# A change to a kernel

A Trainium2 kernel in raw Bass for eight cores. Each change is traced through the code before it is run; then its result is given, and at the end why.

## The inputs

From the reference program:

~~~python
kernel_name = 'mk_xattn_ffn_d2_seqx_r4_23f0f0'
~~~

The reference program's inputs, by name, type and shape, before any split over the cores:

~~~text
x: float32 [2, 1024, 256]
ctx_1024: float32 [2, 64, 256]
L0_xattn_Wq: float32 [256, 512]
L0_xattn_Wk: float32 [256, 512]
L0_xattn_Wv: float32 [256, 512]
L0_xattn_Wo: float32 [512, 256]
L0_xattn_bo: float32 [256]
L0_ffn_W1: float32 [8, 1024, 256]
L0_ffn_b1: float32 [8, 1024]
L0_ffn_W2: float32 [8, 256, 1024]
L0_ffn_b2: float32 [8, 256]
L1_xattn_Wq: float32 [256, 256]
L1_xattn_Wk: float32 [256, 256]
L1_xattn_Wv: float32 [256, 256]
L1_xattn_Wo: float32 [256, 256]
L1_ffn_gamma_x: float32 [256]
L1_ffn_gamma_slot: float32 [256]
L1_ffn_slot_embeds: float32 [8, 128, 256]
L1_ffn_w1: float32 [256, 1024]
L1_ffn_w2: float32 [1024, 256]
~~~

## The kernel

This version passes the check below. Parts that the changes do not touch are left out, as marked.

~~~python
import numpy as np
import concourse.bass as bass
from concourse import mybir
from contextlib import ExitStack
F32 = mybir.dt.float32
F32R = mybir.dt.float32r
ALU = mybir.AluOpType
ACT = mybir.ActivationFunctionType
AXX = mybir.AxisListType.X
CORES = 8
P = 128
BATCH, TOKENS, D = 2, 1024, 256
TILES = TOKENS // P
GROUPS = CORES // BATCH
GT = TOKENS // GROUPS
KT = D // P
KEYS = 64
H0, DH0 = 8, 64
WK = KEYS // GROUPS
H1, DH1 = 16, 16
PAIRS = H1 // 2
PC = 2 * DH1
INTER = 1024
OC = INTER // P
SLOTS = 1024
SM = SLOTS // P
CS = 2 * P
CHUNKS = SLOTS // CS
# ... lines 29 to 70 stand in the diff
PAIR_USERS = [(s[0][0], s[1]) for s in STEPS if s[0] == "T" or s[0] == "L" and s[1] != 3 or s[0] == "L_part" and s[2] == 0]
PAIR_OF = {u: ((n + 1) % 3) for n, u in enumerate(PAIR_USERS)}
PAIR_BEFORE = {u: PAIR_USERS[n - 3] if n >= 3 else None for n, u in enumerate(PAIR_USERS)}
PAIR_BANK = (2, 4, 6)
assert [PAIR_OF[u] for u in (("L", 0), ("L", 1), ("L", 2), ("L", 7), ("T", 6), ("T", 7))] == [1, 2, 0, 1, 2, 0]
PACK = {"ident": P, "ctx": KT * P, "pe": KT * KEYS, "mask_k": P, "mask_v": PC, "gx": KT, "gs": KT, "b1": GROUPS * OC}
def build(nc, x, packed, wq0T, wk0, wv0, wo0, bo, fw, fb2, wkv1T, wqo1T, slot, w1, w2, out):
    es = ExitStack()
    with es:
        base = 1152
        KB = 1024
        def place(name, cols, kb, dt=F32):
            return nc.alloc_sbuf_tensor_at(name, [P, cols], dt, offset=base + int(kb * KB))
        def sem(name):
            return es.enter_context(nc.semaphore(name))
# ... lines 86 to 94 left out
        xTD_hi = place("xTD_hi", KT * TOKENS, 45, F32R)
        xTD_lo = place("xTD_lo", KT * TOKENS, 53, F32R)
        a_hi = place("a_hi", GROUPS * KT * P, 61, F32R)
        a_lo = place("a_lo", GROUPS * KT * P, 65, F32R)
# ... lines 99 to 110 stand in the diff
        pT_hi = place("pT_hi", 2 * P, 210, F32R)
        pT_lo = place("pT_lo", 2 * P, 211, F32R)
        wqo_hi = place("wqo_hi", 2 * KT * D, 109, F32R)
        wqo_lo = place("wqo_lo", 2 * KT * D, 113, F32R)
        wqo_f = place("wqo_f", 2 * KT * D, 113)
        vc = place("vc", PAIRS * PC, 161)
        sig = [place(f"sig{i}", 2 * GT, 163 + 2 * i) for i in range(4)]
        q_hi = [place(f"q_hi{i}", KT * GT, kb, F32R) for i, kb in enumerate((191, 171))]
# ... lines 119 to 122 left out
        for ch, kb in zip("ABCD", (205, 207, 212, 205)):
            lnx[ch] = place(f"ln{ch}", 2 * D, kb)
        for ch, kb in zip("ABC", (175, 214, 218)):
# ... lines 126 to 132 left out
        kT0 = place("kT0", 4 * KEYS, 49)
        vB = place("vB", 2 * 4 * KEYS, 50)
        kc_hi = place("kc_hi", KT * P, 141, F32R)
        kc_lo = place("kc_lo", KT * P, 142, F32R)
# ... lines 137 to 143 stand in the diff
        diag = place("diag", GT, 164)
        part_sum = place("part_sum", 4 * GT, 166)
        e2T_hi = place("e2T_hi", SM * GT, 61, F32R)
        e2T_lo = place("e2T_lo", SM * GT, 69, F32R)
# ... lines 148 to 164 left out
        packs = {}
# ... lines 166 to 169 left out
        ident, ctx_s = packs["ident"], packs["ctx"]
        sc = {}
# ... lines 172 to 179 left out
        psum = es.enter_context(nc.psum_tensor("psum", [P, 8 * 512], F32))
        bank = [psum[:, i * 512:(i + 1) * 512] for i in range(8)]
        a_bank = (2, 3, 4, 6)
        vw_bank = (7, 6)
        y_bank = (bank[1], bank[3])
        def pair(u):
            b = 0 if u == ("L", 3) else PAIR_BANK[PAIR_OF[u]]
            return psum[:, b * 512:(b + 2) * 512]
# ... lines 188 to 194 stand in the diff
             "consts", "ones_done", "hc_ready", "k0_psum", "v0_psum", "kT0_done", "vB_done", "bo_done", "a_psum", "a_hi_done",
             "a_lo_done", "vw_psum", "vwf_done", "vw_hi_done", "vw_lo_done", "l1_psum", "kc_made", "kc_hi_done",
             "kc_lo_done", "vc_made", "wqo_hi_done", "wqo_lo_done"))
        slot_sq, slot_rs, slot_ready, gg_ready, se_psum, se_hid, se_lod = (sem(n) for n in (
            "slot_sq", "slot_rs", "slot_ready", "gg_ready", "se_psum", "se_hi_done", "se_lo_done"))
        w1_hid, w1_lod, w2_hid, w2_lod, warmed = (sem(n) for n in ("w1_hi_done", "w1_lo_done", "w2_hi_done", "w2_lo_done", "warmed"))
        xT_psum, xT_hid, xT_lod = sem("xT_psum"), sem("xT_hi_done"), sem("xT_lo_done")
        bn_done, st_ready, fl_done, ve_ready, rs_ready, ln_ready = {}, {}, sem("fl_done"), {}, {}, {}
        for ch in "ABCD":
            bn_done[ch] = sem(f"bn_done{ch}")
            st_ready[ch] = sem(f"st_ready{ch}")
            ve_ready[ch] = sem(f"ve_ready{ch}")
            rs_ready[ch] = sem(f"rs_ready{ch}")
# ... lines 208 to 217 stand in the diff
            "l_own", "top_done", "top_psum", "top_neg", "diag_done", "spread_psum", "own_shift", "own_exp", "sum_step", "sum_psum"))
        (l_psum, l_max, l_exp, l_rec, l_norm, t_psum, t_hid, t_lod, sl_psum, slT_hid, slT_lod) = (sem(n) for n in (
            "l_psum", "l_max", "l_exp", "l_rec", "l_norm", "t_psum", "t_hi_done", "t_lo_done",
            "sl_psum", "slT_hi_done", "slT_lo_done"))
        (h_psum, g_act, g_hi, g_lo, p_part, pr_hid, pr_lod, e2_hid, e2_lod, y_psum, y_rec, y_ready) = (sem(n) for n in (
# ... lines 223 to 226 left out
        def f(ap):
            return ap.bitcast(F32)
# ... lines 229 to 235 left out
            tiles = (xTD_hi, xTD_lo) if ch == "D" else (xT_hi[ch], xT_lo[ch])
            s = slice(g * GT, (g + 1) * GT) if ch == "D" else slice(0, GT)
            return [t[:, :].rearrange("p (k n) -> p k n", k=KT)[:, :, s] for t in tiles]
        def xT_bank(ch, g):
            return bank[XT_TURN[ch, g] % 2]
        def quarters(t, q):
            return t[:, q * 512:(q + 1) * 512]
        def wait_pair(eng, u):
# ... lines 244 to 246 left out
            if was[0] == "L":
                eng.wait_ge(l_own, was[1] + 1)
            else:
                eng.wait_ge(t_lod, was[1] + 1)
        block = es.enter_context(nc.Block())
        @block.sync
# ... lines 253 to 262 stand in the diff
                sp.dma_start(pack[:, :], packed).then_inc(in_pack, 16)
            def load_q0():
                sp.dma_start(wq0s[:, :], wq0T).then_inc(in_q0, 16)
            def load_b2():
                sp.wait_ge(consts, 3)
                sp.dma_start(z0[0:1, :], fb2).then_inc(in_b2, 16)
            def load_kv1():
                sp.dma_start(wkv1s[:, :], wkv1T).then_inc(in_kv1, 16)
            def load_qo():
                sp.dma_start(wqo_f[:, :], wqo1T).then_inc(in_qo, 16)
            def load_slot():
                sp.dma_start(slot_s[:, :], slot).then_inc(in_slot, 16)
            steps = {"ld_pack": load_pack, "ld_q0": load_q0, "ld_x": load_x, "ld_w": load_w, "ld_b2": load_b2, "ld_kv1": load_kv1, "ld_qo": load_qo, "ld_slot": load_slot}
            for name, *which in STEPS:
                if name in steps:
# ... lines 278 to 284 stand in the diff
            sp.dma_start(w1_f[:, :], w1).then_inc(in_ew1, 16)
            ov = out.rearrange("(t p) d -> t p d", p=P)
            for u in range(2):
                sp.wait_ge(y_ready, u + 1)
                sp.dma_start(ov[u, :, :], y[u][:, :]).then_inc(out_done, 16)
            sp.wait_ge(out_done, 32)
        @block.gpsimd
        def _(pool):
            g_ = nc.gpsimd
            g_.memset(ones[:, :], 1.0).then_inc(consts, 1)
# ... lines 295 to 333 stand in the diff
                pool.wait_ge(slot_rs, 1)
                g_.tensor_tensor(sc["rss"], sc["ss"], sc["mhalf"], ALU.pow).then_inc(slot_rs, 1)
                pool.wait_ge(slot_rs, 2)
                g_.tensor_scalar(sc["rss"], sc["rss"], float(D) ** 0.5, None, ALU.mult).then_inc(slot_rs, 1)
                pool.wait_ge(slot_rs, 3)
                for i in range(2):
                    rows = slot_s[:, i * (4 * D):(i + 1) * (4 * D)].rearrange("p (m n) -> p m n", m=4)
                    g_.tensor_tensor(rows, rows, sc["rss"][:, 4 * i:4 * i + 4].unsqueeze(2).to_broadcast([P, 4, D]), ALU.mult).then_inc(slot_ready, 1)
            def normed(ch, g):
                pool.wait_ge(xn_hid, g + 1)
                part = slice(g * 2 * D, (g + 1) * 2 * D)
                g_.tensor_tensor(xn_lo[:, part], lnx["D"][:, :], f(xn_hi[:, part]), ALU.subtract).then_inc(xn_lod, 1)
            def heads_v():
                pool.wait_ge(vw_hid, 1)
                g_.tensor_tensor(vw_lo[:, :], vw_f[:, :], f(vw_hi[:, :]), ALU.subtract).then_inc(vw_lod, 1)
            def wqo():
                pool.wait_ge(wqo_hid, 1)
                g_.tensor_tensor(wqo_lo[:, :], wqo_f[:, :], f(wqo_hi[:, :]), ALU.subtract).then_inc(wqo_lod, 1)
            def w2_(i):
                pool.wait_ge(w2_hid, i + 1)
                g_.tensor_tensor(quarters(w2_lo, i), quarters(w2_f, i), f(quarters(w2_hi, i)), ALU.subtract).then_inc(w2_lod, 1)
            def own_sum():
                pool.wait_ge(own_exp, 2)
                g_.tensor_tensor(part_sum[:, :], own_l[:, 0:4 * GT], own_l[:, 4 * GT:8 * GT], ALU.add).then_inc(sum_step, 1)
                pool.wait_ge(sum_step, 1)
# ... lines 359 to 365 stand in the diff
        @block.scalar
        def _(act):
            a_ = nc.scalar
            for dst, src, there in ((wk0s, wk0, in_k0), (wv0s, wv0, in_v0), (wo0s, wo0, in_o0)):
                act.dma_start(dst[:, :], src).then_inc(there, 16)
            act.dma_start(bo_s[:, :], bo.to_broadcast([P, D])).then_inc(in_bo, 16)
            def copy(dst, src, done):
                a_.activation(dst, src, ACT.Copy).then_inc(done, 1)
# ... lines 374 to 379 stand in the diff
            def keys():
                act.wait_ge(consts, 1)
                copy(ones_r[:, :], ones[:, :], ones_done)
                act.wait_ge(k0_psum, 1)
                copy(kT0[:, :], bank[0][:, 0:4 * KEYS], kT0_done)
            def heads_k():
# ... lines 386 to 390 left out
            def heads_v():
                act.wait_ge(vwf_done, 2)
                copy(vw_hi[:, :], vw_f[:, :], vw_hid)
            def softmax(g):
                act.wait_ge(e_in, g + 1)
                a_.activation(probs[:, :], probs[:, :], ACT.Exp, scale=DH0 ** -0.5).then_inc(e_out, 1)
            def probsT(g):
                act.wait_ge(pT_psum, g + 1)
                if g >= 1:
                    act.wait_ge(a_out, g)
                copy(pT_hi[:, :], bank[3][:, 0:2 * P], pT_hid)
            def l1_keys():
                act.wait_ge(kc_made, 1)
                copy(kc_hi[:, :], kc_f[:, :], kc_hid)
            def wqo():
                act.wait_ge(in_qo, 16)
                copy(wqo_hi[:, :], wqo_f[:, :], wqo_hid)
            def csplit(g):
                act.wait_ge(w_used, 4 * g + 4)
# ... lines 410 to 424 stand in the diff
                act.wait_ge(se_psum, q + 1)
                a_.activation(quarters(se_hi, q), bank[7], ACT.Copy, scale=sc["gg"][:, q // 2:q // 2 + 1]).then_inc(se_hid, 1)
            def query(g):
# ... lines 428 to 430 left out
                copy(q_hi[g % 2][:, :], bank[2], q_hid)
            def sig_(g, j):
# ... lines 433 to 436 left out
                a_.activation(sig[j][:, :], bank[6 + j % 2], ACT.Sigmoid, scale=DH1 ** -0.5).then_inc(s_sig, 1)
            def val(g, ct):
                act.wait_ge(o_part, 2 * g + 2)
                copy(o_hi[:, :], bank[3], o_hid)
            def normed(ch, g):
                act.wait_ge(ln_ready["D"], 2 * g + 2)
                copy(xn_hi[:, g * 2 * D:(g + 1) * 2 * D], lnx["D"][:, :], xn_hid)
            def logits(m):
# ... lines 445 to 447 left out
                a_.activation(ef[m % 3][:, :], pair(("L", m)), ACT.Exp, bias=sc["ncol"][:, m:m + 1],
                              accum_out=sc["zcol"][:, m:m + 1]).then_inc(l_exp, 1)
# ... lines 450 to 464 left out
            def w2_(i):
                act.wait_ge(in_ew2, 16)
                copy(quarters(w2_hi, i), quarters(w2_f, i), w2_hid)
            def hidden(c, j):
# ... lines 469 to 472 left out
                a_.activation(hf[j % 2][:, :], bank[4 + j % 2], ACT.Gelu).then_inc(g_act, 1)
            def expert(c, j):
                if j == 3:
                    act.wait_ge(p_part, 4 * c + 4)
                    copy(quarters(pr_hi, c), bank[0], pr_hid)
            def spread(i):
                act.wait_ge(own_shift, i + 1)
                half = own_l[:, i * 4 * GT:(i + 1) * 4 * GT]
                a_.activation(half, half, ACT.Exp).then_inc(own_exp, 1)
            def own_split(i):
                act.wait_ge(own_exp, i + 1)
# ... lines 484 to 490 stand in the diff
                if name in steps:
                    steps[name](*which)
                if (name, *which) == ("softmax", GROUPS - 1):
                    a_.activation(sc["warm"][:, 0:1], ones[:, 0:1], ACT.Sigmoid).then_inc(warmed, 1)
                if (name, *which) == ("S_out", 2):
                    a_.activation(sc["warm"][:, 1:2], ones[:, 0:1], ACT.Gelu).then_inc(warmed, 1)
        @block.vector
        def _(dve):
            v_ = nc.vector
            def low(dst, src, hi, done):
                v_.tensor_tensor(dst, src, f(hi), ALU.subtract).then_inc(done, 1)
            def stats(ch, g):
# ... lines 503 to 510 left out
            def aggr(ch, g):
# ... lines 512 to 514 left out
                for u in range(2):
                    v_.bn_aggr(sc["mv" + ch][:, 2 * u:2 * u + 2], sc["bn" + ch][:, 6 * u:6 * u + 6]).then_inc(st_ready[ch], 1)
# ... lines 517 to 520 left out
                v_.tensor_scalar(sc["floor"], var, LN_EPS, NORM_EPS ** 2 / D, ALU.add, ALU.mult).then_inc(fl_done, 1)
                dve.wait_ge(fl_done, g + 1)
                v_.tensor_tensor(sc["veD"], sc["floor"], var, ALU.max).then_inc(ve_ready["D"], 1)
            def normed(ch, g):
# ... lines 525 to 527 left out
                if g >= 1:
                    dve.wait_ge(xT_psum, XT_TURN[ch, g - 1] + 1)
                for u in range(2):
                    v_.tensor_scalar(lnx[ch][:, u * D:(u + 1) * D], xs[:, (2 * g + u) * D:(2 * g + u + 1) * D],
                                     sc["mv" + ch][:, 2 * u:2 * u + 1], sc["rs" + ch][:, u:u + 1],
# ... lines 533 to 538 stand in the diff
                v_.tensor_tensor(xg(g), xg(g), bank[b], ALU.add).then_inc(x_ready[ch], 1)
            def keys():
# ... lines 541 to 546 stand in the diff
                for par in range(2):
                    rows = slice(DH0 * par, DH0 * (par + 1))
                    v_.tensor_copy(vB[rows, :].rearrange("p (n r j) -> p n r j", r=2, j=WK)[:, :, par, :],
                                   bank[1][rows, 0:4 * KEYS].rearrange("p (n j) -> p n j", j=WK)).then_inc(vB_done, 1)
            def heads_k():
                for i in range(4):
# ... lines 553 to 555 left out
                    v_.tensor_tensor(view(a_lo), bank[a_bank[i]][:, 0:4 * KEYS].rearrange("p (h g j) -> p h g j", h=4, g=GROUPS),
                                     f(view(a_hi)), ALU.subtract).then_inc(a_lod, 1)
                dve.wait_ge(in_bo, 16)
                v_.tensor_scalar(bo_s[:, :], bo_s[:, :], 1.0 / H0, None, ALU.mult).then_inc(bo_done, 1)
            def heads_v():
# ... lines 561 to 568 left out
            def scores_max(g):
# ... lines 570 to 573 left out
            def scores(g):
# ... lines 575 to 578 left out
            def softmax_sum(g):
# ... lines 580 to 583 left out
            def softmax_rec(g):
# ... lines 585 to 588 left out
            def softmax(g):
                dve.wait_ge(rc_done, g + 1)
                v_.tensor_tensor(pv, pv, wide(sc["rc"]), ALU.mult).then_inc(p_ready, 1)
            def probsT(g):
                dve.wait_ge(pT_hid, g + 1)
                low(pT_lo[:, :], bank[3][:, 0:2 * P], pT_hi[:, :], pT_lod)
            def attend(g):
                dve.wait_ge(a_out, g + 1)
                residual("B", g, 6)
            def l1_keys():
# ... lines 599 to 605 left out
            def l1_values():
# ... lines 607 to 609 left out
            def csplit(g):
                dve.wait_ge(c_hid, g + 1)
                low(c_lo[g % 2][:, :], bank[5], c_hi[g % 2][:, :], c_lod)
            def ffn(g):
                dve.wait_ge(b_out, g + 1)
                residual("C", g, 4)
            def se_scale():
                v_.tensor_tensor(sc["gg"], packs["gx"], packs["gs"], ALU.mult).then_inc(gg_ready, 1)
            def se(q):
# ... lines 619 to 621 left out
            def query(g):
                dve.wait_ge(q_hid, g + 1)
                low(q_lo[g % 2][:, :], bank[2], q_hi[g % 2][:, :], q_lod)
            def val(g, ct):
                dve.wait_ge(o_hid, g + 1)
                low(o_lo[:, :], bank[3], o_hi[:, :], o_lod)
            def proj(g):
# ... lines 629 to 646 left out
            def hidden(c, j):
# ... lines 648 to 654 left out
            def expert(c, j):
# ... lines 656 to 658 left out
            def own_top():
                dve.wait_ge(l_own, SM)
                v_.tensor_reduce(top[:, :], own_l[:, :].rearrange("p (m n) -> p n m", m=SM), AXX, ALU.max).then_inc(top_done, 1)
            def own_topT():
# ... lines 663 to 665 left out
                for u in range(2):
                    v_.tensor_scalar(diag[:, u * P:(u + 1) * P], ident, sc["nrow"][:, u:u + 1], None, ALU.mult).then_inc(diag_done, 1)
            def spread(i):
                dve.wait_ge(spread_psum, 1)
                half = own_l[:, i * 4 * GT:(i + 1) * 4 * GT].rearrange("p (m n) -> p m n", m=4)
                v_.tensor_tensor(half, half, bank[7][:, 0:GT].unsqueeze(1).to_broadcast([P, 4, GT]), ALU.add).then_inc(own_shift, 1)
            def own_split(i):
                dve.wait_ge(e2_hid, i + 1)
                half = slice(i * 4 * GT, (i + 1) * 4 * GT)
                low(e2T_lo[:, half], own_l[:, half], e2T_hi[:, half], e2_lod)
            def own_sumT():
                dve.wait_ge(sum_psum, 1)
                v_.reciprocal(sc["rrow"], bank[6][:, 0:2]).then_inc(y_rec, 1)
            def finish():
                dve.wait_ge(y_rec, 1)
                for u in range(2):
# ... lines 682 to 688 stand in the diff
                     "own_sumT_out": own_sumT, "finish": finish}
            for name, *which in STEPS:
                if name in steps:
                    steps[name](*which)
        @block.tensor
        def _(pe_):
# ... lines 695 to 700 stand in the diff
                elif n == 1:
                    pe_.wait_ge(vB_done, 2)
                if n == 0:
                    pe_.wait_ge(kT0_done, 1)
                for k in range(KT):
                    for u in range(2):
# ... lines 707 to 712 stand in the diff
            def project_ctx(b, w, done):
                for ct in range(4):
                    for k in range(KT):
                        last = mm(bank[b][:, ct * KEYS:(ct + 1) * KEYS], w[:, k * 512 + ct * P:k * 512 + (ct + 1) * P],
                                  hcT[:, k * KEYS:(k + 1) * KEYS], start=k == 0, stop=k == KT - 1, skip_group_check=True)
                last.then_inc(done, 1)
            def warm():
                pe_.wait_ge(consts, 1)
                for _ in range(WARM_UP):
                    mm(bank[7][:, 0:P], ones[:, :], ones[:, :], start=True, stop=True, skip_group_check=True)
            def keys():
# ... lines 724 to 726 left out
            def values():
                pe_.wait_ge(in_v0, 16)
                project_ctx(1, wv0s, v0_psum)
            def heads_k():
                pe_.wait_ge(in_q0, 16)
                pe_.wait_ge(kT0_done, 1)
                for k in range(KT):
                    for h in range(H0):
                        par, i = h % 2, h // 2
                        rows = slice(DH0 * par, DH0 * (par + 1))
# ... lines 737 to 739 left out
            def heads_v():
                pe_.wait_ge(vB_done, 2)
                pe_.wait_ge(in_o0, 16)
                for g in range(GROUPS):
                    if g == 2:
                        pe_.wait_ge(a_lod, 4)
                    for ct in range(4):
                        rows, b = slice(PC * ct, PC * (ct + 1)), (ct * GROUPS + g) * 2 * WK
# ... lines 748 to 751 left out
            def l1_keys():
# ... lines 753 to 759 left out
            def l1_values():
                pe_.wait_ge(kc_made, 1)
                for k in range(KT):
                    last = mm(bank[7][:, 0:D], ctx_s[:, k * P:(k + 1) * P], wkv1s[:, (2 * k + 1) * D:(2 * k + 2) * D], start=k == 0, stop=k == KT - 1,
                              skip_group_check=True)
                last.then_inc(l1_psum, 1)
            def se(q):
# ... lines 767 to 776 left out
            def scores(g):
# ... lines 778 to 786 left out
                last.then_inc(sc_psum, 1)
            def probsT(g):
                pe_.wait_ge(p_ready, g + 1)
                if g >= 1:
                    pe_.wait_ge(pT_lod, g)
                for u in range(2):
                    last = nc.tensor.transpose(bank[3][:, u * P:(u + 1) * P], probs[:, u * P:(u + 1) * P], ident)
                last.then_inc(pT_psum, 1)
            def attend(g):
                pe_.wait_ge(pT_lod, g + 1)
                if g == 0:
                    pe_.wait_ge(vw_lod, 1)
                else:
                    pe_.wait_ge(x_ready["B"], g)
                for u in range(2):
# ... lines 802 to 820 stand in the diff
                else:
                    pe_.wait_ge(x_ready["C"], g)
                for u in range(2):
                    o = bank[4][:, u * D:(u + 1) * D]
                    for k in range(KT):
                        split3(o, tokens("B", k, u), both(c_hi[g % 2], c_lo[g % 2], k * D, D), k == 0, False)
                    mm(o, ones_r[:, :], z_lo[g % 2][:, :], start=False, stop=False, skip_group_check=True)
                    last = mm(o, ones_r[:, :], z_hi[g % 2][:, :], start=False, stop=True, skip_group_check=True)
                last.then_inc(b_out, 1)
            def query(g):
                pe_.wait_ge(xT_lod, XT_TURN["C", g] + 1)
                if g == 0:
                    pe_.wait_ge(wqo_lod, 1)
                    pe_.wait_ge(e_in, GROUPS)
# ... lines 835 to 841 left out
            def sig_(g, half):
# ... lines 843 to 849 left out
                for ct in range(KT):
                    for n, (keys, q) in enumerate(((kc_hi, q_lo), (kc_lo, q_hi), (kc_hi, q_hi))):
                        for i in range(2):
                            rows = slice(PC * (2 * half + i), PC * (2 * half + i + 1))
# ... lines 854 to 857 left out
            def val(g, ct):
# ... lines 859 to 870 left out
            def proj(g):
# ... lines 872 to 882 left out
            def L_part(m, g):
# ... lines 884 to 899 left out
            def L(m):
# ... lines 901 to 910 left out
                    last = nc.tensor.transpose(pair(("T", m))[:, t * P:(t + 1) * P], ef[m % 3][:, t * P:(t + 1) * P], ident)
# ... lines 912 to 924 left out
            def hidden(c, j):
# ... lines 926 to 938 left out
            def expert(c, j):
# ... lines 940 to 950 left out
            def own_topT():
# ... lines 952 to 956 left out
            def spread():
                pe_.wait_ge(diag_done, 2)
                mm(bank[7][:, 0:GT], ones[:, :], diag[:, :], start=True, stop=True, skip_group_check=True).then_inc(spread_psum, 1)
            def own_sumT():
# ... lines 961 to 964 left out
            def combine(c):
# ... lines 966 to 976 left out
            steps = {"warm": warm, "keys": keys, "values": values, "heads_k": heads_k, "heads_v": heads_v, "xT": xT, "l1_keys": l1_keys, "l1_values": l1_values, "se": se, "scores": scores, "probsT": probsT, "attend": attend,
# ... lines 978 to 989 left out
def kernel(**inputs):
# ... lines 991 to 1006 left out
    fw = np.stack([a["L0_ffn_W1"].reshape(CORES, P, WPARTS, 2 * D), a["L0_ffn_W2"].transpose(0, 2, 1).reshape(CORES, P, WPARTS, 2 * D)], axis=3)
    fw = c(fw.reshape(CORES, P, WPARTS, 4 * D).transpose(0, 2, 1, 3))
# ... lines 1009 to 1012 left out
    for core in range(CORES):
# ... lines 1014 to 1038 left out
~~~

## The check

Each version is built for the chip and then run in the instruction-level simulator with its race detector on. The run must end, and the outputs must be finite and agree with the reference within bounds. A version can fail by a data race, a semaphore race, a deadlock, NaN or inf, wrong values, a read of memory that it has not written, or a refusal by the build. The simulator fills memory that was never written with NaN and refuses most reads of bytes that still belong to an earlier tile.

## Change 1, to the kernel above

~~~diff
--- before.py
+++ after.py
@@ -29,42 +29,41 @@
 LN_EPS, NORM_EPS = 1e-5, 1e-12
 WARM_UP = 12
 WPARTS = 4
+WBUFS = 3
 ORDER = """
 ld_pack ld_q0 ld_x.0 ld_w.0.0 ld_x.1 ld_w.0.1 ld_w.0.2 ld_w.0.3 ld_x.2 ld_x.3 ld_b2 ld_kv1 ld_w.1.0 ld_w.1.1 ld_w.1.2 ld_w.1.3
-ld_qo ld_slot warm keys keys_out stats.A.0 aggr.A.0 rstd.A.0 values normed.A.0 fuse.0.0 ld_w.2.0 heads_k values_out stats.A.1
-aggr.A.1 heads_k_out bias.0.0 fuse.0.1 ld_w.2.1 xT.A.0 xT_out.A.0 rstd.A.1 heads_v normed.A.1 scores.0 heads_v_out
-scores_max.0 bias.0.1 fuse.0.2 ld_w.2.2 bias.0.2 scores_out.0 bias.0.3 bias_sum.0.0 bias_sum.0.1 stats.A.2 xT.A.1 fuse.0.3
-ld_w.2.3 aggr.A.2 stats.A.3 softmax.0 softmax_sum.0 xT_out.A.1 softmax_rec.0 heads_v_lo rstd.A.2 zsplit.0 l1_keys
-softmax_out.0 probsT.0 csplit.0 scores.1 probsT_out.0 wqo attend.0 fuse.1.0 ld_w.3.0 normed.A.2 scores_max.1 scores_out.1
-fuse.1.1 ld_w.3.1 attend_out.0 softmax.1 xT.A.2 aggr.A.3 bias.1.0 bias.1.1 bias.1.2 bias.1.3 stats.B.0 aggr.B.0 squares.0
-softmax_sum.1 l1_keys_out softmax_rec.1 softmax_out.1 xT_out.A.2 fuse.1.2 ld_w.3.2 squares.1 probsT.1 scores.2 rstd.A.3
-rstd.B.0 normed.B.0 probsT_out.1 xT.B.0 scores_max.2 scores_out.2 softmax.2 normed.A.3 softmax_sum.2 attend.1 fuse.1.3
-ld_w.3.3 xT_out.B.0 attend_out.1 stats.B.1 wqo_lo se_scale xT.A.3 softmax_rec.2 xT_out.A.3 ffn.0 aggr.B.1 bias_sum.1.0
-rstd.B.1 l1_values ffn_out.0 scores.3 csplit.1 softmax_out.2 stats.C.0 probsT.2 l1_values_out probsT_out.2 fuse.2.0
-scores_max.3 se.0 aggr.C.0 scores_out.3 softmax.3 normed.B.1 attend.2 rstd.C.0 normed.C.0 softmax_sum.3 xT.C.0 softmax_rec.3
-attend_out.2 xT_out.C.0 softmax_out.3 se_out.0 bias_sum.1.1 bias.2.0 xT.B.1 query.0 probsT.3 zsplit.1 xT_out.B.1 se.1 bias.2.1
-se_out.1 stats.B.2 bias.2.2 ffn.1 ffn_out.1 se.2 query_out.0 bias.2.3 bias_sum.2.0 stats.C.1 probsT_out.3 fuse.2.1 fuse.2.2
-aggr.C.1 rstd.C.1 aggr.B.2 rstd.B.2 fuse.2.3 se_out.2 normed.C.1 xT.C.1 normed.B.2 bias_sum.2.1 attend.3 xT_out.C.1 se.3
-attend_out.3 xT.B.2 query.1 csplit.2 se_out.3 bias.3.0 xT_out.B.2 sig.0.0 fuse.3.0 stats.B.3 zsplit.2 ffn.2 sig_out.0.0
-query_out.1 ffn_out.2 aggr.B.3 stats.C.2 aggr.C.2 bias.3.1 bias.3.2 bias.3.3 fuse.3.1 sig_out.0.1 sig.0.1 sig_out.0.2 fuse.3.2
-sig_out.0.3 val.0.0 rstd.C.2 normed.C.2 rstd.B.3 xT.C.2 sig.1.0 normed.B.3 xT_out.C.2 val.0.1 bias_sum.3.0 fuse.3.3 xT.B.3
-sig_out.1.0 val_out.0.1 xT_out.B.3 proj.0 proj_out.0 csplit.3 bias_sum.3.1 query.2 stats.D.0 zsplit.3 sig_out.1.1 sig.1.1
-ffn.3 sig_out.1.2 aggr.D.0 query_out.2 val.1.0 sig_out.1.3 sig.2.0 rstd.D.0 ffn_out.3 sig_out.2.0 stats.C.3 aggr.C.3 rstd.C.3
-normed.D.0 val.1.1 normed.C.3 sig_out.2.1 normed_out.D.0 val_out.1.1 sig.2.1 sig_out.2.2 sig_out.2.3 xT.C.3 xT.D.0 xT_out.C.3
-proj.1 query.3 proj_out.1 val.2.0 w2.0 xT_out.D.0 stats.D.1 w2.1 query_out.3 aggr.D.1 val.2.1 val_out.2.1 rstd.D.1 w2.2
-normed.D.1 sig.3.0 sig_out.3.0 normed_out.D.1 sig_out.3.1 proj.2 sig.3.1 sig_out.3.2 proj_out.2 sig_out.3.3 stats.D.2 aggr.D.2
-rstd.D.2 val.3.0 val.3.1 xT.D.1 val_out.3.1 xT_out.D.1 normed.D.2 normed_out.D.2 proj.3 xT.D.2 L_part.0.0 proj_out.3 stats.D.3
-L_part.1.0 aggr.D.3 L_part.0.1 rstd.D.3 xT_out.D.2 L_part.2.0 normed.D.3 normed_out.D.3 xT.D.3 L_part.1.1 xT_out.D.3
-L_part.0.2 L_part.0.3 L_part.1.2 L_part.2.1 L_part.2.2 L_part.1.3 L_out.0 L_part.2.3 T.0 L_out.1 L_out.2 L.3 T_out.0 T.1
-T_out.1 L_out.3 L.4 L_out.4 L.5 T.2 L_out.5 S.0 T_out.2 T.3 T_out.3 w1.0 w1.1 S_out.0 L.6 T.4 L_out.6 T_out.4 w1.2 w1.3 S.1
-T.5 T_out.5 L.7 S_out.1 L_out.7 T.6 own_top T_out.6 S.2 hidden.0.0 hidden_out.0.0 own_topT T.7 T_out.7 hidden.0.1
-hidden_out.0.1 hidden.0.2 hidden_out.0.2 hidden.0.3 own_topT_out S_out.2 S.3 spread w2.3 expert.0.0 expert.0.1 hidden_out.0.3
-hidden.1.0 spread_out.0 spread_out.1 hidden_out.1.0 hidden.1.1 expert.0.2 expert.0.3 hidden_out.1.1 expert_out.0.3 own_sum
-hidden.1.2 hidden_out.1.2 hidden.1.3 hidden_out.1.3 expert.1.0 expert.1.1 expert.1.2 expert.1.3 hidden.2.0 expert_out.1.3
-S_out.3 hidden_out.2.0 hidden.2.1 hidden_out.2.1 hidden.2.2 hidden_out.2.2 hidden.2.3 own_split.0 hidden_out.2.3 expert.2.0
-expert.2.1 hidden.3.0 hidden_out.3.0 expert.2.2 expert.2.3 own_split.1 hidden.3.1 hidden_out.3.1 own_sumT expert_out.2.3
-hidden.3.2 hidden_out.3.2 hidden.3.3 expert.3.0 own_sumT_out expert.3.1 expert.3.2 hidden_out.3.3 expert.3.3 combine.0
-expert_out.3.3 combine.1 combine.2 combine.3 finish
+ld_qo ld_slot warm keys bias keys_out stats.A.0 aggr.A.0 rstd.A.0 values normed.A.0 fuse.0.0 ld_w.2.0 heads_k values_out
+stats.A.1 aggr.A.1 heads_k_out fuse.0.1 ld_w.2.1 xT.A.0 xT_out.A.0 rstd.A.1 heads_v normed.A.1 scores.0 heads_v_out
+scores_max.0 fuse.0.2 ld_w.2.2 scores_out.0 stats.A.2 xT.A.1 fuse.0.3 xT.Z.0 xT_out.Z.0 ld_w.2.3 aggr.A.2 stats.A.3 softmax.0
+softmax_sum.0 xT_out.A.1 softmax_rec.0 heads_v_lo rstd.A.2 l1_keys softmax_out.0 probsT.0 csplit.0 scores.1 probsT_out.0 wqo
+attend.0 fuse.1.0 ld_w.3.0 normed.A.2 scores_max.1 scores_out.1 fuse.1.1 ld_w.3.1 attend_out.0 softmax.1 xT.A.2 aggr.A.3
+stats.B.0 aggr.B.0 squares.0 softmax_sum.1 l1_keys_out softmax_rec.1 softmax_out.1 xT_out.A.2 fuse.1.2 ld_w.3.2 squares.1
+probsT.1 scores.2 rstd.A.3 rstd.B.0 normed.B.0 probsT_out.1 xT.B.0 scores_max.2 scores_out.2 softmax.2 normed.A.3
+softmax_sum.2 attend.1 fuse.1.3 xT.Z.1 xT_out.Z.1 ld_w.3.3 xT_out.B.0 attend_out.1 stats.B.1 wqo_lo se_scale xT.A.3
+softmax_rec.2 xT_out.A.3 ffn.0 aggr.B.1 rstd.B.1 l1_values ffn_out.0 scores.3 csplit.1 softmax_out.2 stats.C.0 probsT.2
+l1_values_out probsT_out.2 fuse.2.0 scores_max.3 se.0 aggr.C.0 scores_out.3 softmax.3 normed.B.1 attend.2 rstd.C.0 normed.C.0
+softmax_sum.3 xT.C.0 softmax_rec.3 attend_out.2 xT_out.C.0 softmax_out.3 se_out.0 xT.B.1 query.0 probsT.3 xT_out.B.1 se.1
+se_out.1 stats.B.2 ffn.1 ffn_out.1 se.2 query_out.0 stats.C.1 probsT_out.3 fuse.2.1 fuse.2.2 aggr.C.1 rstd.C.1 aggr.B.2
+rstd.B.2 fuse.2.3 xT.Z.2 xT_out.Z.2 se_out.2 normed.C.1 xT.C.1 normed.B.2 attend.3 xT_out.C.1 se.3 attend_out.3 xT.B.2 query.1
+csplit.2 se_out.3 xT_out.B.2 sig.0.0 fuse.3.0 stats.B.3 ffn.2 sig_out.0.0 query_out.1 ffn_out.2 aggr.B.3 stats.C.2 aggr.C.2
+fuse.3.1 sig_out.0.1 sig.0.1 sig_out.0.2 fuse.3.2 sig_out.0.3 val.0.0 rstd.C.2 normed.C.2 rstd.B.3 xT.C.2 sig.1.0 normed.B.3
+xT_out.C.2 val.0.1 fuse.3.3 xT.Z.3 xT_out.Z.3 xT.B.3 sig_out.1.0 val_out.0.1 xT_out.B.3 proj.0 proj_out.0 csplit.3 query.2
+stats.D.0 sig_out.1.1 sig.1.1 ffn.3 sig_out.1.2 aggr.D.0 query_out.2 val.1.0 sig_out.1.3 sig.2.0 rstd.D.0 ffn_out.3
+sig_out.2.0 stats.C.3 aggr.C.3 rstd.C.3 normed.D.0 val.1.1 normed.C.3 sig_out.2.1 normed_out.D.0 val_out.1.1 sig.2.1
+sig_out.2.2 sig_out.2.3 xT.C.3 xT.D.0 xT_out.C.3 proj.1 query.3 proj_out.1 val.2.0 w2.0 xT_out.D.0 stats.D.1 w2.1 query_out.3
+aggr.D.1 val.2.1 val_out.2.1 rstd.D.1 w2.2 normed.D.1 sig.3.0 sig_out.3.0 normed_out.D.1 sig_out.3.1 proj.2 sig.3.1
+sig_out.3.2 proj_out.2 sig_out.3.3 stats.D.2 aggr.D.2 rstd.D.2 val.3.0 val.3.1 xT.D.1 val_out.3.1 xT_out.D.1 normed.D.2
+normed_out.D.2 proj.3 xT.D.2 L_part.0.0 proj_out.3 stats.D.3 L_part.1.0 aggr.D.3 L_part.0.1 rstd.D.3 xT_out.D.2 L_part.2.0
+normed.D.3 normed_out.D.3 xT.D.3 L_part.1.1 xT_out.D.3 L_part.0.2 L_part.0.3 L_part.1.2 L_part.2.1 L_part.2.2 L_part.1.3
+L_out.0 L_part.2.3 T.0 L_out.1 L_out.2 L.3 T_out.0 T.1 T_out.1 L_out.3 L.4 L_out.4 L.5 T.2 L_out.5 S.0 T_out.2 T.3 T_out.3
+w1.0 w1.1 S_out.0 L.6 T.4 L_out.6 T_out.4 w1.2 w1.3 S.1 T.5 T_out.5 L.7 S_out.1 L_out.7 T.6 own_top T_out.6 S.2 hidden.0.0
+hidden_out.0.0 own_topT T.7 T_out.7 hidden.0.1 hidden_out.0.1 hidden.0.2 hidden_out.0.2 hidden.0.3 own_topT_out S_out.2 S.3
+spread w2.3 expert.0.0 expert.0.1 hidden_out.0.3 hidden.1.0 spread_out.0 spread_out.1 hidden_out.1.0 hidden.1.1 expert.0.2
+expert.0.3 hidden_out.1.1 expert_out.0.3 own_sum hidden.1.2 hidden_out.1.2 hidden.1.3 hidden_out.1.3 expert.1.0 expert.1.1
+expert.1.2 expert.1.3 hidden.2.0 expert_out.1.3 S_out.3 hidden_out.2.0 hidden.2.1 hidden_out.2.1 hidden.2.2 hidden_out.2.2
+hidden.2.3 own_split.0 hidden_out.2.3 expert.2.0 expert.2.1 hidden.3.0 hidden_out.3.0 expert.2.2 expert.2.3 own_split.1
+hidden.3.1 hidden_out.3.1 own_sumT expert_out.2.3 hidden.3.2 hidden_out.3.2 hidden.3.3 expert.3.0 own_sumT_out expert.3.1
+expert.3.2 hidden_out.3.3 expert.3.3 combine.0 expert_out.3.3 combine.1 combine.2 combine.3 finish
 """
 STEPS = [tuple(int(part) if part.isdigit() else part for part in word.split(".")) for word in ORDER.split()]
 XT_TURN = {s[1:]: n for n, s in enumerate(s for s in STEPS if s[0] == "xT")}
@@ -99,12 +98,11 @@
         vw_hi = place("vw_hi", GROUPS * D, 69, F32R)
         vw_lo = place("vw_lo", GROUPS * D, 73, F32R)
         vw_f = place("vw_f", GROUPS * D, 73)
-        w12r = [place(f"w12r{i}", 2 * OC * D, 77 + 16 * i) for i in range(2)]
-        prod = place("prod", OC * D, 117)
+        w12r = [place(f"w12r{i}", 2 * OC * D, kb) for i, kb in enumerate((77, 93, 145)[:WBUFS])]
+        b1z = place("b1z", GROUPS * OC * PC, 117)
         c_hi = [place(f"c_hi{i}", KT * D, 125 + 4 * i, F32R) for i in range(2)]
         c_lo = [place(f"c_lo{i}", KT * D, 127 + 4 * i, F32R) for i in range(2)]
         z0 = place("z0", GROUPS * D, 133)
-        z = [place(f"z{i}", D, 199 + i) for i in range(2)]
         z_hi = [place(f"z_hi{i}", D, 201 + i, F32R) for i in range(2)]
         z_lo = [place(f"z_lo{i}", D, 203 + i, F32R) for i in range(2)]
         probs = place("probs", 2 * P, 209)
@@ -137,7 +135,7 @@
         kc_f = place("kc_f", KT * P, 142)
         hcT = place("hcT", KT * KEYS, 139)
         bo_s = place("bo_s", D, 140)
-        sq = place("sq", SM * D, 153)
+        sq = [place(f"sq{i}", 4 * D, kb) for i, kb in enumerate((179, 121))]
         slot_s = place("slot_s", SM * D, 183)
         own_l = place("own_l", SM * GT, 214)
         top = place("top", GT, 163)
@@ -188,7 +186,7 @@
         in_pack, in_k0, in_v0, in_q0, in_o0, in_bo, in_b2, in_kv1, in_qo, in_slot = (
             sem(n) for n in ("in_pack", "in_k0", "in_v0", "in_q0", "in_o0", "in_bo", "in_b2", "in_kv1", "in_qo", "in_slot"))
         in_x = [sem(f"in_x{i}") for i in range(GROUPS)]
-        in_w = [[sem(f"in_w{i}_{k}") for k in range(WPARTS)] for i in range(2)]
+        in_w = [[sem(f"in_w{i}_{k}") for k in range(WPARTS)] for i in range(WBUFS)]
         in_ew1, in_ew2, out_done = (sem(n) for n in ("in_ew1", "in_ew2", "out_done"))
         (consts, ones_done, hc_ready, k0_psum, v0_psum, kT0_done, vB_done, bo_done, a_psum, a_hid, a_lod, vw_psum, vwf_done,
          vw_hid, vw_lod, l1_psum, kc_made, kc_hid, kc_lod, vc_made, wqo_hid, wqo_lod) = (sem(n) for n in (
@@ -208,10 +206,9 @@
             ln_ready[ch] = sem(f"ln_ready{ch}")
         x_ready = {"B": sem("x1_ready"), "C": sem("x2_ready"), "D": sem("x3_ready")}
         xn_hid, xn_lod = sem("xn_hi_done"), sem("xn_lo_done")
-        (sc_psum, mx_done, e_in, e_out, sm_done, rc_done, p_ready, pT_psum, pT_hid, pT_lod, a_out, w_used, c_hid, c_lod, z_prod, z_step,
-         z_hid, z_lod, b_out) = (sem(n) for n in (
+        (sc_psum, mx_done, e_in, e_out, sm_done, rc_done, p_ready, pT_psum, pT_hid, pT_lod, a_out, w_used, c_hid, c_lod, b1z_ready, b_out) = (sem(n) for n in (
              "sc_psum", "mx_done", "e_in", "e_out", "sm_done", "rc_done", "p_ready", "pT_psum", "pT_hi_done", "pT_lo_done", "a_out",
-             "w_used", "c_hi_done", "c_lo_done", "z_prod", "z_step", "z_hi_done", "z_lo_done", "b_out"))
+             "w_used", "c_hi_done", "c_lo_done", "b1z_ready", "b_out"))
         (q_psum, q_hid, q_lod, s_psum, s_sig, o_part, o_hid, o_lod, c_out) = (sem(n) for n in (
              "q_psum", "q_hi_done", "q_lo_done", "s_psum", "s_sig", "o_part", "o_hi_done", "o_lo_done", "c_out"))
         (l_own, top_done, top_psum, top_neg, diag_done, spread_psum, own_shift, own_exp, sum_step, sum_psum) = (sem(n) for n in (
@@ -253,10 +250,10 @@
         def _(sp):
             def load_w(g, k):
                 part = slice(k * 4 * D, (k + 1) * 4 * D)
-                if g >= 2:
-                    sp.wait_ge(w_used, 4 * (g - 2) + k + 1)
-                    sp.wait_ge(z_prod, 4 * (g - 2) + k + 1)
-                sp.dma_start(w12r[g % 2][:, part], fw[g, k]).then_inc(in_w[g % 2][k], 16)
+                if g >= WBUFS:
+                    sp.wait_ge(w_used, 4 * (g - WBUFS) + k + 1)
+                    sp.wait_ge(xT_psum, XT_TURN["Z", g - WBUFS] + 1)
+                sp.dma_start(w12r[g % WBUFS][:, part], fw[g, k]).then_inc(in_w[g % WBUFS][k], 16)
             def load_x(g):
                 sp.dma_start(xg(g), x[g]).then_inc(in_x[g], 16)
             def load_pack():
@@ -278,7 +275,7 @@
                     steps[name](*which)
             sp.wait_ge(se_lod, 4)
             sp.wait_ge(l1_psum, 2)
-            sp.wait_ge(z_step, 4 * GROUPS)
+            sp.wait_ge(xT_psum, XT_TURN["Z", GROUPS - 1] + 1)
             sp.wait_ge(b_out, GROUPS)
             sp.dma_start(w2_f[:, :], w2).then_inc(in_ew2, 16)
             sp.wait_ge(c_out, GROUPS)
@@ -295,39 +292,14 @@
             g_.memset(vB[:, :], 0.0).then_inc(consts, 1)
             g_.memset(z0[:, :], 0.0).then_inc(consts, 1)
             g_.memset(sc["mhalf"], -0.5).then_inc(consts, 1)
-            pool.wait_ge(consts, 4)
-            def bias(g, k):
-                w2k = w12r[g % 2][:, (4 * k + 2) * D:(4 * k + 4) * D]
-                pool.wait_ge(in_pack, 16)
-                pool.wait_ge(in_w[g % 2][k], 16 * (g // 2 + 1))
-                if k == 0 and g >= 1:
-                    pool.wait_ge(z_step, 4 * g)
-                pair_of = lambda t: t.rearrange("p (c n) -> p c n", c=2)
-                g_.tensor_tensor(pair_of(prod[:, 2 * k * D:2 * (k + 1) * D]), pair_of(w2k), packs["b1"][:, g * OC + 2 * k:g * OC + 2 * k + 2].unsqueeze(2).to_broadcast([P, 2, D]),
-                                 ALU.mult).then_inc(z_prod, 1)
-            def bias_sum(g, i):
-                if i == 0:
-                    pool.wait_ge(z_prod, 4 * g + 4)
-                    g_.tensor_tensor(prod[:, 0:4 * D], prod[:, 0:4 * D], prod[:, 4 * D:8 * D], ALU.add).then_inc(z_step, 1)
-                    return
-                pool.wait_ge(z_step, 4 * g + 1)
-                g_.tensor_tensor(prod[:, 0:2 * D], prod[:, 0:2 * D], prod[:, 2 * D:4 * D], ALU.add).then_inc(z_step, 1)
-                pool.wait_ge(z_step, 4 * g + 2)
-                g_.tensor_tensor(prod[:, 0:D], prod[:, 0:D], prod[:, D:2 * D], ALU.add).then_inc(z_step, 1)
-                pool.wait_ge(z_step, 4 * g + 3)
-                pool.wait_ge(in_b2, 16)
-                if g >= 2:
-                    pool.wait_ge(z_lod, g - 1)
-                g_.tensor_tensor(z[g % 2][:, :], prod[:, 0:D], z0[:, g * D:(g + 1) * D], ALU.add).then_inc(z_step, 1)
+            g_.memset(b1z[:, :], 0.0).then_inc(consts, 1)
+            pool.wait_ge(consts, 5)
             def rstd(ch, g):
                 if ch != "D":
                     pool.wait_ge(st_ready[ch], 2 * g + 2)
                     g_.tensor_scalar(sc["ve" + ch], sc["mv" + ch][:, 1:4:2], LN_EPS, None, ALU.add).then_inc(ve_ready[ch], 1)
                 pool.wait_ge(ve_ready[ch], g + 1)
                 g_.tensor_tensor(sc["rs" + ch], sc["ve" + ch], sc["mhalf"][:, 0:2], ALU.pow).then_inc(rs_ready[ch], 1)
-            def zsplit(g):
-                pool.wait_ge(z_hid, g + 1)
-                g_.tensor_tensor(z_lo[g % 2][:, :], z[g % 2][:, :], f(z_hi[g % 2][:, :]), ALU.subtract).then_inc(z_lod, 1)
             def se_scale():
                 pool.wait_ge(slot_sq, 2)
                 g_.tensor_scalar(sc["ss"], sc["ss"], NORM_EPS ** 2, None, ALU.max).then_inc(slot_rs, 1)
@@ -359,7 +331,7 @@
                 g_.tensor_tensor(part_sum[:, 0:2 * GT], part_sum[:, 0:2 * GT], part_sum[:, 2 * GT:4 * GT], ALU.add).then_inc(sum_step, 1)
                 pool.wait_ge(sum_step, 2)
                 g_.tensor_tensor(part_sum[:, 0:GT], part_sum[:, 0:GT], part_sum[:, GT:2 * GT], ALU.add).then_inc(sum_step, 1)
-            steps = {"heads_v_lo": heads_v, "wqo_lo": wqo, "own_sum": own_sum, "bias": bias, "bias_sum": bias_sum, "rstd": rstd, "zsplit": zsplit, "se_scale": se_scale, "normed_out": normed, "w2": w2_}
+            steps = {"heads_v_lo": heads_v, "wqo_lo": wqo, "own_sum": own_sum, "rstd": rstd, "se_scale": se_scale, "normed_out": normed, "w2": w2_}
             for name, *which in STEPS:
                 if name in steps:
                     steps[name](*which)
@@ -374,6 +346,11 @@
             xT_used = {"A": sc_psum, "B": b_out, "C": q_psum}
             def xT(ch, g):
                 act.wait_ge(xT_psum, XT_TURN[ch, g] + 1)
+                if ch == "Z":
+                    if g >= 2:
+                        act.wait_ge(b_out, g - 1)
+                    copy(z_hi[g % 2][:, :], xT_bank(ch, g)[:, 0:D], xT_hid)
+                    return
                 if ch != "D" and g >= 1:
                     act.wait_ge(xT_used[ch], g)
                 copy(xT_dst(ch, g)[0], xT_bank(ch, g).rearrange("p (k n) -> p k n", k=KT), xT_hid)
@@ -410,15 +387,10 @@
                 if g >= 2:
                     act.wait_ge(b_out, g - 1)
                 copy(c_hi[g % 2][:, :], bank[5], c_hid)
-            def zsplit(g):
-                if g >= 2:
-                    act.wait_ge(b_out, g - 1)
-                act.wait_ge(z_step, 4 * g + 4)
-                copy(z_hi[g % 2][:, :], z[g % 2][:, :], z_hid)
             def squares(i):
                 act.wait_ge(in_slot, 16)
                 for m in range(4 * i, 4 * i + 4):
-                    last = a_.activation(sq[:, m * D:(m + 1) * D], slot_s[:, m * D:(m + 1) * D], ACT.Square, accum_out=sc["ss"][:, m:m + 1])
+                    last = a_.activation(sq[i][:, m % 4 * D:(m % 4 + 1) * D], slot_s[:, m * D:(m + 1) * D], ACT.Square, accum_out=sc["ss"][:, m:m + 1])
                 last.then_inc(slot_sq, 1)
             def se(q):
                 act.wait_ge(gg_ready, 1)
@@ -484,7 +456,7 @@
                 half = slice(i * 4 * GT, (i + 1) * 4 * GT)
                 copy(e2T_hi[:, half], own_l[:, half], e2_hid)
             steps = {"keys_out": keys, "heads_k_out": heads_k, "heads_v_out": heads_v, "squares": squares,
-                     "xT_out": xT, "softmax": softmax, "probsT_out": probsT, "l1_keys_out": l1_keys, "wqo": wqo, "csplit": csplit, "zsplit": zsplit,
+                     "xT_out": xT, "softmax": softmax, "probsT_out": probsT, "l1_keys_out": l1_keys, "wqo": wqo, "csplit": csplit,
                      "se_out": se, "query_out": query, "sig_out": sig_, "val_out": val, "normed_out": normed, "L_out": logits,
                      "T_out": weights_T, "S_out": slots, "w1": w1_, "w2": w2_, "hidden_out": hidden, "expert_out": expert, "spread_out": spread, "own_split": own_split}
             for name, *which in STEPS:
@@ -533,6 +505,9 @@
                                      ALU.subtract, ALU.mult).then_inc(ln_ready[ch], 1)
             def xT(ch, g):
                 dve.wait_ge(xT_hid, XT_TURN[ch, g] + 1)
+                if ch == "Z":
+                    low(z_lo[g % 2][:, :], xT_bank(ch, g)[:, 0:D], z_hi[g % 2][:, :], xT_lod)
+                    return
                 hi, lo = xT_dst(ch, g)
                 low(lo, xT_bank(ch, g).rearrange("p (k n) -> p k n", k=KT), hi, xT_lod)
             def residual(ch, g, b):
@@ -541,6 +516,9 @@
                 dve.wait_ge(in_pack, 16)
                 v_.tensor_tensor(hcT[:, :].rearrange("p (k s) -> p k s", k=KT), ctx_s.rearrange("p (k c s) -> p k c s", k=KT, c=2)[:, :, 0, :],
                                  packs["pe"].rearrange("p (k s) -> p k s", k=KT), ALU.add).then_inc(hc_ready, 1)
+            def bias():
+                dve.wait_ge(consts, 5)
+                v_.tensor_copy(b1z[:, :].rearrange("p (c n) -> p c n", n=PC)[:, :, 0], packs["b1"]).then_inc(b1z_ready, 1)
             def values():
                 dve.wait_ge(consts, 2)
                 dve.wait_ge(v0_psum, 1)
@@ -682,7 +660,7 @@
                     dve.wait_ge(y_psum, u + 1)
                     v_.scalar_tensor_tensor(out=y[u][:, :], in0=y_bank[u][:, 0:D], scalar=sc["rrow"][:, u:u + 1],
                                             in1=xs[:, u * D:(u + 1) * D], op0=ALU.mult, op1=ALU.add).then_inc(y_ready, 1)
-            steps = {"keys": keys, "values_out": values, "heads_k_out": heads_k, "heads_v_out": heads_v, "stats": stats, "aggr": aggr, "normed": normed, "xT_out": xT, "scores_max": scores_max, "scores_out": scores, "softmax_sum": softmax_sum, "softmax_rec": softmax_rec, "softmax_out": softmax, "probsT_out": probsT, "attend_out": attend,
+            steps = {"keys": keys, "bias": bias, "values_out": values, "heads_k_out": heads_k, "heads_v_out": heads_v, "stats": stats, "aggr": aggr, "normed": normed, "xT_out": xT, "scores_max": scores_max, "scores_out": scores, "softmax_sum": softmax_sum, "softmax_rec": softmax_rec, "softmax_out": softmax, "probsT_out": probsT, "attend_out": attend,
                      "l1_keys_out": l1_keys, "l1_values_out": l1_values, "csplit": csplit, "ffn_out": ffn, "se_scale": se_scale, "se_out": se,
                      "query_out": query, "val_out": val, "proj_out": proj, "L_out": logits, "T_out": weights_T,
                      "S_out": slots, "w1": w1_, "hidden_out": hidden, "expert_out": expert, "own_top": own_top, "own_topT_out": own_topT, "spread_out": spread, "own_split": own_split,
@@ -695,6 +673,9 @@
             mm = nc.tensor.matmul
             def xT(ch, g):
                 n = XT_TURN[ch, g]
+                if ch == "Z":
+                    bias(g, n)
+                    return
                 pe_.wait_ge(ln_ready[ch], 2 * g + 2)
                 if n >= 2:
                     pe_.wait_ge(xT_lod, n - 1)
@@ -707,6 +688,18 @@
                         last = nc.tensor.transpose(xT_bank(ch, g)[:, k * GT + u * P:k * GT + (u + 1) * P],
                                                    lnx[ch][:, u * D + k * P:u * D + (k + 1) * P], ident)
                 last.then_inc(xT_psum, 1)
+            def bias(g, n):
+                pe_.wait_ge(xT_lod, n - 1)
+                if g == 0:
+                    pe_.wait_ge(b1z_ready, 1)
+                    pe_.wait_ge(in_b2, 16)
+                for k in range(WPARTS):
+                    pe_.wait_ge(in_w[g % WBUFS][k], 16 * (g // WBUFS + 1))
+                for c in range(OC):
+                    rows, w2c = slice(PC * (c % 4), PC * (c % 4 + 1)), (4 * (c // 2) + 2 + c % 2) * D
+                    mm(xT_bank("Z", g)[rows, 0:D], b1z[:, (g * OC + c) * PC:(g * OC + c + 1) * PC], w12r[g % WBUFS][:, w2c:w2c + D],
+                       start=c < 4, stop=4 < c, skip_group_check=True)
+                mm(xT_bank("Z", g)[0:PC, 0:D], ident[:, 0:PC], z0[:, g * D:(g + 1) * D], start=False, stop=True, skip_group_check=True).then_inc(xT_psum, 1)
             def tokens(ch, k, u=None):
                 lo, n = (k * GT, GT) if u is None else (k * GT + u * P, P)
                 return both(xT_hi[ch], xT_lo[ch], lo, n)
@@ -802,19 +795,19 @@
                     last = split3(bank[6][:, u * D:(u + 1) * D], both(pT_hi, pT_lo, u * P, P), both(vw_hi, vw_lo, g * D, D), True, True)
                 last.then_inc(a_out, 1)
             def fuse(g, k):
-                pe_.wait_ge(in_w[g % 2][k], 16 * (g // 2 + 1))
+                pe_.wait_ge(in_w[g % WBUFS][k], 16 * (g // WBUFS + 1))
                 if k == 0 and g >= 1:
                     pe_.wait_ge(c_lod, g)
                 for c in (2 * k, 2 * k + 1):
                     w1c, w2c = (4 * k + c % 2) * D, (4 * k + 2 + c % 2) * D
                     for m in range(KT):
-                        last = mm(bank[5][:, m * D:(m + 1) * D], w12r[g % 2][:, w1c + m * P:w1c + (m + 1) * P],
-                                  w12r[g % 2][:, w2c:w2c + D], start=c == 0 and m == 0, stop=c == OC - 1 and m == KT - 1,
+                        last = mm(bank[5][:, m * D:(m + 1) * D], w12r[g % WBUFS][:, w1c + m * P:w1c + (m + 1) * P],
+                                  w12r[g % WBUFS][:, w2c:w2c + D], start=c == 0 and m == 0, stop=c == OC - 1 and m == KT - 1,
                                   skip_group_check=True)
                 last.then_inc(w_used, 1)
             def ffn(g):
                 pe_.wait_ge(c_lod, g + 1)
-                pe_.wait_ge(z_lod, g + 1)
+                pe_.wait_ge(xT_lod, XT_TURN["Z", g] + 1)
                 pe_.wait_ge(xT_lod, XT_TURN["B", g] + 1)
                 if g == 0:
                     pe_.wait_ge(ones_done, 1)
~~~

### Trace

1. Hunks in order.
 - ORDER: `bias` becomes one step after `keys`, `bias_sum` and `zsplit` vanish, and `xT.Z.g xT_out.Z.g` appear after `fuse.g.3`; WBUFS=3.
 - Placement: third `w12r` at 145, `b1z` at 117, `prod` and `z` removed, `sq` split to 179 and 121.
 - Semaphores: three sets of `in_w`; `z_prod`, `z_step`, `z_hid`, `z_lod` go; `b1z_ready` arrives.
 - SP: `load_w` waits from g=3 on `w_used` and `xT_psum`; the tail waits on the last Z turn.
 - Pool: memset of `b1z` (consts to 5); the bias arithmetic is removed.
 - ACT and DVE: a Z branch in `xT` writing `z_hi` and `z_lo`; DVE `bias` copies b1.
 - PE: `bias(g, n)` writes a turn bank (0 or 1); `fuse` and `ffn` are re-indexed.

2. Is the new matmul sum right? PC=32, so `rows` is one 32-partition quadrant, c%4. `start=c < 4` opens each quadrant once; c=4..7 add. For c=4 `stop=4 < c` is False, and the `ident[:, 0:PC]` product with z0 follows in quadrant 0. The Trainium skill's PSUM page says groups in different quadrants of one bank are independent, so the four openings do not clear each other. Column 0 of each 32-column block of `b1z` holds b1 column g*OC+c. Chunk c of W2 is at (4*(c//2)+2+c%2)*D, as in `fuse`. Rows 0, 32, 64 and 96 hold partial sums, and `ones_r` in `ffn` adds over partitions. The value is sound.

3. Are the operands written first? `b1z`: memset, `consts` 5, DVE copy, `b1z_ready`, PE waits at g=0. z0: `in_b2` is waited. W2: all four `in_w[g % WBUFS][k]` at 16*(g//3+1), giving 16,16,16,32. `b1z` has 4*8*32=1024 columns, 117 to 121 KiB, and `sq[1]` is 121 to 125; they do not overlap. What else stands at 145..161 and 179..183 is in lines left out, so that stays undecided.

4. Does the W reload wait enough? g=3 reuses buffer 0: `w_used` at least k+1 (fuse.0.k done) and `xT_psum` at least XT_TURN["Z",0]+1. Both readers of that part are covered.

5. Turn numbers, counted from the `xT` words: A.0=0, A.1=1, Z.0=2, A.2=3, B.0=4, Z.1=5, A.3=6, C.0=7, B.1=8, Z.2=9, C.1=10, B.2=11, C.2=12, Z.3=13, B.3=14. Bank is turn%2. Everything here counts `xT_hid` and `xT_lod` as though outs ran in turn order. Do the `xT_out` words keep that order? They read A.0, Z.0, A.1, A.2, Z.1, B.0, A.3 and so on. Two pairs are swapped: Z.0 ahead of A.1 and Z.1 ahead of B.0. From Z.2 onward the printed order agrees.

6. Does the first swap deadlock? ACT Z.0 waits `xT_psum` 3 and brings `xT_hid` to 2. DVE Z.0 waits `xT_hid` 3, so it needs ACT's A.1 copy. Between the two on ACT only `softmax.0` stands, waiting for `e_in` 1 from DVE `scores_out.0`, which precedes Z.0 on DVE. ACT A.1 needs `sc_psum` 1 and `xT_psum` 2, both from earlier PE work. So `xT_hid` reaches 3 and DVE goes on; no cycle.

7. Does the first swap expose bank 1? After DVE Z.0 `xT_lod` is 2, though A.1 has not been split. PE turn 3 (xT.A.2) waits only `xT_lod` 2 and rewrites bank 1. However, PE runs `probsT.0` first, which waits `p_ready` 1. DVE produces that in `softmax_out.0`, queued behind `xT_out.A.1`. VectorE is a strict FIFO queue, so on this path A.1's subtraction precedes. The counting is off, but another wait covers this trip.

8. Second swap. ACT: `xT_out.Z.1` (waits `xT_psum` 6, hid to 5), then `xT_out.B.0` (hid to 6). DVE: Z.1 waits `xT_hid` 6, satisfied once ACT has copied B.0; its `low` reads bank 5%2=1 and takes `xT_lod` to 5. Only then comes `xT_out.B.0`, whose `low` reads bank 4%2=0 and takes `xT_lod` to 6.

9. Who writes bank 0 next? PE turn 6, `xT.A.3`. Its waits are `pe_.wait_ge(ln_ready[ch], 2 * g + 2)`, that is 8, and `pe_.wait_ge(xT_lod, n - 1)`, that is 5. `ln_ready["A"]` 8 comes from `normed.A.3`, ahead of `xT_out.Z.1` on DVE. `xT_lod` 5 is met by Z.1's subtraction, not B.0's. So the transposes into bank 0 may begin while DVE's `low` for B.0 reads bank 0.

10. Does something else hold PE, as in step 7? On PE the words between `xT.Z.1` and `xT.A.3` are none: `xT_out.Z.1 ld_w.3.3 xT_out.B.0 attend_out.1 stats.B.1 wqo_lo se_scale` belong to ACT, DVE, SP and Pool. The earlier PE steps, `attend.1`, `fuse.1.3` and Z.1's own wait of `xT_lod` 4, lie before B.0's split. No printed wait closes this. In the old ORDER B.0's out stood before A.3 with matching counts; the inserted Z.1 is what shifts the count by one.

11. What follows on the machine? PE is released exactly as DVE starts its next instruction, the B.0 subtraction from bank 0. A TensorE write and a VectorE read would meet on the same bank and quadrants, and the Trainium skill describes that as a bank collision with wrong read data. `xT_lo["B"]` could also take A.3's values.

12. Remaining turns. Z.2 (turn 9) waits `xT_lod` 8 and Z.3 waits 12; outs there are in order. `z_hi[g % 2]` reuse at g=2 waits `b_out` 1, and DVE's `z_lo` write follows ACT through `xT_hid`. `ffn.0` waits `xT_lod` 3 and 5; the 5 for turn 4 is likewise met by Z.1, but PE reaches `ffn.0` after `xT.A.3`, so bank 0 is the earlier fault.

13. Weighing: no cycle was found, and the arithmetic holds. The unordered pair on PSUM bank 0, PE's `xT.A.3` against DVE's `xT_out.B.0`, exists on every schedule because no wait links them. The hidden placements could only add faults. The expected first failure is a data race reported on bank 0.

Verdict before the run: it fails with a data race (chance of passing: 6 in 100).

### Result

The version failed with a data race.

~~~text
PsumBankConflict: PSUM bank conflict (core 0): PE WRITE(psum) and the earlier DVE READ(psum) both use PSUM bank 0, partitions 0-31, and nothing orders them: the earlier instruction is DVE instruction #66 and engine PE is only synchronized with DVE instructions through #65.
Prior Instruction I-785 : DVE TensorTensor wait:S[xT_hi_done]>=5 out=[dt.float32r@xT_loB_102_set:[[512, 128], [1, 512]]] in=[dt.float32@psum_set:[[4096, 128], [1, 512]], dt.float32@xT_hiB_101_set:[[512, 128], [1, 512]]] op=AluOpType.subtract  update:S[xT_lo_done]++1
Current Instruction I-1446 :  PE Matmult wait:S[xT_lo_done]>=5 out=[dt.float32@psum_set:[[4096, 128], [1, 128]]] in=[dt.float32@pack_50_set:[[708, 128], [1, 128]], dt.float32@lnA_95_set:[[512, 128], [1, 128]]] start_tensor_calc=True stop_tensor_calc=True is_transpose=True tile_size=(128, 128) tile_position=(0, 0) 
~~~

## Trying a fix

Steps 8 to 10 found it: I-785 is DVE's `low` for `xT_out.B.0` (`xT_hi_done` 5), I-1446 PE's `xT.A.3`, released by `xT_lo_done` 5. Outs must follow turn order, so both pairs step 5 lists are restored, Z.0 after A.1 and Z.1 after B.0.

~~~diff
--- before.py
+++ after.py
@@ -35,10 +35,10 @@
 ld_qo ld_slot warm keys bias keys_out stats.A.0 aggr.A.0 rstd.A.0 values normed.A.0 fuse.0.0 ld_w.2.0 heads_k values_out
 stats.A.1 aggr.A.1 heads_k_out fuse.0.1 ld_w.2.1 xT.A.0 xT_out.A.0 rstd.A.1 heads_v normed.A.1 scores.0 heads_v_out
-scores_max.0 fuse.0.2 ld_w.2.2 scores_out.0 stats.A.2 xT.A.1 fuse.0.3 xT.Z.0 xT_out.Z.0 ld_w.2.3 aggr.A.2 stats.A.3 softmax.0
-softmax_sum.0 xT_out.A.1 softmax_rec.0 heads_v_lo rstd.A.2 l1_keys softmax_out.0 probsT.0 csplit.0 scores.1 probsT_out.0 wqo
+scores_max.0 fuse.0.2 ld_w.2.2 scores_out.0 stats.A.2 xT.A.1 fuse.0.3 xT.Z.0 ld_w.2.3 aggr.A.2 stats.A.3 softmax.0
+softmax_sum.0 xT_out.A.1 xT_out.Z.0 softmax_rec.0 heads_v_lo rstd.A.2 l1_keys softmax_out.0 probsT.0 csplit.0 scores.1 probsT_out.0 wqo
 attend.0 fuse.1.0 ld_w.3.0 normed.A.2 scores_max.1 scores_out.1 fuse.1.1 ld_w.3.1 attend_out.0 softmax.1 xT.A.2 aggr.A.3
 stats.B.0 aggr.B.0 squares.0 softmax_sum.1 l1_keys_out softmax_rec.1 softmax_out.1 xT_out.A.2 fuse.1.2 ld_w.3.2 squares.1
 probsT.1 scores.2 rstd.A.3 rstd.B.0 normed.B.0 probsT_out.1 xT.B.0 scores_max.2 scores_out.2 softmax.2 normed.A.3
-softmax_sum.2 attend.1 fuse.1.3 xT.Z.1 xT_out.Z.1 ld_w.3.3 xT_out.B.0 attend_out.1 stats.B.1 wqo_lo se_scale xT.A.3
+softmax_sum.2 attend.1 fuse.1.3 xT.Z.1 ld_w.3.3 xT_out.B.0 xT_out.Z.1 attend_out.1 stats.B.1 wqo_lo se_scale xT.A.3
 softmax_rec.2 xT_out.A.3 ffn.0 aggr.B.1 rstd.B.1 l1_values ffn_out.0 scores.3 csplit.1 softmax_out.2 stats.C.0 probsT.2
 l1_values_out probsT_out.2 fuse.2.0 scores_max.3 se.0 aggr.C.0 scores_out.3 softmax.3 normed.B.1 attend.2 rstd.C.0 normed.C.0
~~~

With outs in turn order, `xT_lod` 5 is reached by B.0's subtraction, so `xT.A.3` follows the last read of bank 0; likewise `xT_lod` 2 means A.1 for turn 3. The moved outs wait only for earlier PE turns, so no cycle appears. `ffn.0` counts 3 and 5 now name Z.0 and B.0. The remaining risk is an overlap at 145 or 179 KiB with placements in left-out lines, which the first failure could have hidden. Chance of passing: 87 in 100.

The patched version passed the check.

The run confirms that the patched order is free of reported faults; it was not on a chip. The patch cures the fault, keeps the whole change and gives up only the early Z splits. Neither pair was restored alone in a run, and step 7 shows another wait covering the first pair, so "must" is too strong there. "wait only for earlier PE turns" is false: on DVE the moved outs wait on `xT_hid`, raised by ACT's copies.

## Why change 1 failed

`xT_hid` and `xT_lod` are shared counters, waited on by turn number. A wait for `n - 1` proves that turn n-2 is split only if that split is among the first n-1 that are issued, and issuing them in `XT_TURN` order ensures this; this rule comes from the code. In the first kernel there was no Z turn, and the `xT_out` words followed turn order.

The Trainium skill's PSUM page says that a TensorE write and a VectorE read that meet in one bank and quadrant at the same time raise an error, and that the read mostly gets wrong data, so a run on a chip could fail where the two overlap (not run).

The trace in hindsight. Steps 8 to 10 decided it. Recounted, the turns 4, 5 and 6, their banks 0, 1 and 0, and the waits agree with the code.

One remark in step 10 is too loose: "the inserted Z.1 is what shifts the count by one". The patched version keeps `xT.Z.1`; the position of its `xT_out` ahead of B.0's is the cause.

Step 7 found the first swapped pair covered by `probsT.0`; the message names only bank 0 at the later pair, which fits. Its words "waits only `xT_lod` 2" are false: `xT.A.2` also waits for `ln_ready["A"]` 6, which comes from `normed.A.2`, queued behind `xT_out.A.1` on DVE, so that wait covers the pair too. The passing run settles the placements of step 3 for the simulator, a step that rested on left-out lines. It also supports steps 2 and 4. It says nothing of step 6, since it undoes that swap; the failing message, whose two instructions stand behind the first swapped pair, fits step 6.

To carry over. When a new user joins a round of banks guarded by one shared counter, list the order in which each engine's releases are issued beside the turn order. A wait for count n-1 proves that turn n-2 is done only if its release is among the first n-1 issued. Where it is not, look for another wait that orders the two accesses.
